# A change to a kernel

A Trainium2 kernel in raw Bass. Each change is traced through the code before it is run; then its result is given, and at the end why.

## The inputs

The reference program's inputs, by name, type and shape:

~~~text
x: float32 [16, 128, 128]
ctx_1024: float32 [16, 128, 128]
L0_xattn_Wq: float32 [128, 128]
L0_xattn_bq: float32 [128]
L0_xattn_Wk: float32 [128, 128]
L0_xattn_bk: float32 [128]
L0_xattn_Wv: float32 [128, 128]
L0_xattn_bv: float32 [128]
L0_xattn_Wo: float32 [128, 128]
L0_xattn_bo: float32 [128]
L0_ffn_Wqkv: float32 [6, 128, 3072]
L0_ffn_q_scale: float32 [6, 64]
L0_ffn_k_scale: float32 [6, 64]
L0_ffn_Wo: float32 [6, 1024, 128]
L0_ffn_ln_g: float32 [6, 128]
L0_ffn_ln_b: float32 [6, 128]
L0_ffn_W1: float32 [6, 128, 682]
L0_ffn_b1: float32 [6, 682]
L0_ffn_W2: float32 [6, 341, 128]
L0_ffn_b2: float32 [6, 128]
L1_xattn_Wq_c: float32 [128, 128]
L1_xattn_bq_c: float32 [128]
L1_xattn_Wk_s: float32 [128, 128]
L1_xattn_bk_s: float32 [128]
L1_xattn_Wv_s: float32 [128, 128]
L1_xattn_bv_s: float32 [128]
L1_xattn_Wq_s: float32 [128, 128]
L1_xattn_bq_s: float32 [128]
L1_xattn_Wk_c: float32 [128, 128]
L1_xattn_bk_c: float32 [128]
L1_xattn_Wv_c: float32 [128, 128]
L1_xattn_bv_c: float32 [128]
L1_xattn_Wg: float32 [128, 256]
L1_xattn_bg: float32 [128]
L1_ffn_wqkv: float32 [2, 128, 1536]
L1_ffn_q_scale: float32 [2, 64]
L1_ffn_k_scale: float32 [2, 64]
L1_ffn_wo: float32 [2, 512, 128]
L1_ffn_ln_g: float32 [2, 128]
L1_ffn_ln_b: float32 [2, 128]
L1_ffn_w1: float32 [2, 128, 682]
L1_ffn_b1: float32 [2, 682]
L1_ffn_w2: float32 [2, 341, 128]
L1_ffn_b2: float32 [2, 128]
~~~

## The kernel

This version passes the check below. Parts that the changes do not touch are left out, as marked.

~~~python
from contextlib import ExitStack
import numpy as np
import concourse.bass as bass
from concourse import mybir
ALU = mybir.AluOpType
ACT = mybir.ActivationFunctionType
F32 = mybir.dt.float32
I32 = mybir.dt.int32
BF16 = mybir.dt.bfloat16
AX = mybir.AxisListType
P = 128
NB = 16
TOK = NB * P
BLK = 512
NBLK = TOK // BLK
HU = 8
DH = 64
XH, XD = 16, 8
HID = int(P * 4 * 2 / 3)
CH = [(0, 128), (128, 128), (256, HID - 256)]
EPS = 1e-5
QK_SCALE = 8.0
MAGIC = float(0x5F3759DF)
MASKED = -1e30
PEEL = 6
def rotary_constants(window):
    half = np.arange(0, DH, 2, dtype=np.float32)
    inv_freq = (1.0 / 10000.0 ** (half / DH)).astype(np.float32)
    t = np.arange(P, dtype=np.float32)
    freqs = t[:, None] * inv_freq[None, :]
    base = (half + np.float32(0.4 * DH)) / np.float32(1.4 * DH)
    power = (t - P // 2) / np.float32(window // 2)
    scale = base[None, :] ** power[:, None]
    two = lambda a: np.concatenate([a, a], -1)
    cos, sin, scale = two(np.cos(freqs)), np.sin(freqs), two(scale)
    sin = np.concatenate([-sin, sin], -1)
    return [a.astype(np.float32) for a in (QK_SCALE * cos * scale, QK_SCALE * sin * scale, cos / scale, sin / scale)]
def mask_constant(window):
    i, j = np.arange(P)[:, None], np.arange(P)[None, :]
    return np.where((i < j) | (i > j + window) | (j < (i // window - 1) * window), np.float32(MASKED), np.float32(0))
class Step:
    def __init__(self, units, base, c, r=None):
        self.units, self.base, self.c, self.r = units, base, c, r
    @property
    def parity(self):
        return self.c % 2
    def has(self, lag):
        return self.r is not None or 0 <= self.c - lag < self.units
    def count(self, lag):
        n = self.c + 1 - lag
        if self.r is not None:
            n = self.r * 2 + n
        return self.base + n
    def unit(self, lag):
        return self.c - lag if self.r is None else self.r * 2 + (self.c - lag)
    def half(self, lag):
        n = self.c - lag
        return (n // 2 if self.r is None else self.r + n // 2), n % 2
    def wait(self, eng, sem, lag):
        if self.has(lag):
            eng.wait_ge(sem, self.count(lag))
def run_steps(eng, units, base, last_lag, step):
    for c in range(PEEL):
        step(Step(units, base, c))
    with eng.Fori(0, (units - PEEL) // 2 - 1) as r:
        for c in (PEEL, PEEL + 1):
            step(Step(units, base, c, r))
    for c in range(units - 2, units + last_lag):
        step(Step(units, base, c))
def build(nc, A, out):
# ... lines 71 to 74 left out
    c_vmask = const("c_vmask", np.tile(np.repeat(np.eye(HU), XD, 1).reshape(1, -1), (P, 1)).astype(np.float32))
    c_head = const("c_head", (np.arange(P)[:, None] // XD == np.arange(XH)[None, :]).astype(np.float32))
    with ExitStack() as ctx:
        sb = lambda name, shape, dt=F32: ctx.enter_context(nc.sbuf_tensor(name, shape, dt))
        sem = lambda name: ctx.enter_context(nc.semaphore(name))
        bank = [ctx.enter_context(nc.psum_tensor(f"bank{i}", [P, BLK], F32)) for i in range(8)]
        bank4 = [b[:].rearrange("p (a n) -> p a n", a=4) for b in bank]
        ident = sb("ident", [P, P])
# ... lines 83 to 110 left out
        big = sb("big", [P, 8 * TOK])
        x_q, x_k, x_v = (big[:, i * TOK:(i + 1) * TOK] for i in range(3))
        xk_s = [big[:, 3 * TOK + i * HU * P:3 * TOK + (i + 1) * HU * P].rearrange("p (h t) -> p h t", h=HU) for i in range(2)]
        xv_s = [big[:, 4 * TOK + i * HU * DH:4 * TOK + (i + 1) * HU * DH].rearrange("p (h t) -> p h t", h=HU) for i in range(2)]
# ... lines 115 to 119 left out
        hs = [sb(f"hs{i}", [P, P]) for i in range(2)]
        hv = [sb(f"hv{i}", [P, P]) for i in range(2)]
        v_s = [sb(f"v_s{i}", [P, HU, DH]) for i in range(2)]
        sq = [sb(f"sq{i}", [P, HU, DH]) for i in range(2)]
        rc = [[sb(f"rc{i}{j}", [P, HU, DH]) for j in range(2)] for i in range(2)]
        rs = [[sb(f"rs{i}{j}", [P, HU, DH]) for j in range(2)] for i in range(2)]
# ... lines 126 to 132 left out
        k_blk = sb("k_blk", [P, 4, 2, P])
        xq_s = [sb(f"xq_s{i}", [P, P]) for i in range(2)]
        nmx = sb("nmx", [P, HU])
        rsum = sb("rsum", [P, HU])
# ... lines 137 to 140 left out
        lt_y = [sb(f"lt_y{i}", [P, NB]) for i in range(3)]
        lt_a = sb("lt_a", [P, NB])
        lt_b = sb("lt_b", [P, NB])
        prob = [sb(f"prob{g}", [P, 4, P]) for g in range(2)]
        prob_t = [sb(f"prob_t{g}", [P, 4, P]) for g in range(2)]
        o_tok = sb("o_tok", [P, HU * DH])
        o_t = sb("o_t", [P, 4, P])
# ... lines 148 to 153 left out
        LN = {n: sem("ln_" + n) for n in "mean cen sq var bc xn aff".split()}
        LNT = [sem(f"lnt{i}") for i in range(11)]
        FF = {n: sem("ff_" + n) for n in "lo hi ag gelu hid y z outer".split()}
        XP = {n: sem("xp_" + n) for n in "q k v qe ke ve bq".split()}
        YP = {n: sem("yp_" + n) for n in "w we qk qke v ve g gd gm sg s mx sh ex rs pt pte o rr on ot ote qs".split()}
        COMMON = "s0 s1 mx0 mx1 ex0 ex1 ri0 ri1 pn0 pn1 pt0 pt1 pe0 pe1 o ote y res".split()
        X0 = {n: sem("x0_" + n) for n in COMMON + "kp qp vp".split()}
        AT = {n: sem("at_" + n) for n in COMMON + "hs hv q k v sqq sqk ve rq rk ssq ssk aq ak mq mk qt kt qte kta ktb rot".split()}
        NT = [sem(f"nt{i}") for i in range(11)]
        NETS = [dict(idx=0, H=16, depth=6, units=32, base0=0, ff0=0, ln0=2, pre="L0_ffn_",
# ... lines 164 to 166 left out
        def batch_of(net_idx, st, lag):
            return st.half(lag)[0] if net_idx == 0 else st.unit(lag)
# ... lines 169 to 185 left out
        def ln_act(act, m):
            for k in range(NBLK):
                b = slice(k * BLK, (k + 1) * BLK)
                act.wait_ge(LN["cen"], m * 4 + (k + 1))
                nc.scalar.activation(dev[:, b], cen[:, b], ACT.Square).then_inc(LN["sq"], 1)
        def ln_dve(dve, m, src, dst, affine):
            for k in range(NBLK):
                b = slice(k * BLK, (k + 1) * BLK)
                dve.wait_ge(LN["mean"], m * 4 + (k + 1))
                nc.vector.tensor_tensor(cen[:, b], src[:, b], bank[k][:], ALU.subtract).then_inc(LN["cen"], 1)
            dve.wait_ge(LN["var"], m + 1)
            var = bank[4][:, 0:2 * NB].rearrange("p (b a) -> p b a", a=2)[:, :, 0]
            nc.vector.tensor_scalar(lt_s[:], var, EPS, None, ALU.add).then_inc(LNT[0], 1)
            dve.wait_ge(LNT[0], m + 1)
            nc.vector.tensor_scalar(lt_y[0][:].bitcast(I32), lt_s[:].bitcast(I32), -0.5, MAGIC, ALU.mult, ALU.add
                                    ).then_inc(LNT[1], 1)
            for n in range(3):
                y, dst_y = lt_y[n], lt_y[n + 1] if n < 2 else rstd
                dve.wait_ge(LNT[3 * n + 1], m + 1)
                nc.vector.scalar_tensor_tensor(out=lt_a[:], in0=y[:], scalar=-0.5, in1=y[:], op0=ALU.mult, op1=ALU.mult
                                               ).then_inc(LNT[3 * n + 2], 1)
                dve.wait_ge(LNT[3 * n + 2], m + 1)
                nc.vector.tensor_tensor(lt_b[:], lt_a[:], lt_s[:], ALU.mult).then_inc(LNT[3 * n + 3], 1)
                dve.wait_ge(LNT[3 * n + 3], m + 1)
                nc.vector.scalar_tensor_tensor(out=dst_y[:], in0=lt_b[:], scalar=1.5, in1=y[:], op0=ALU.add, op1=ALU.mult
                                               ).then_inc(LNT[3 * n + 4], 1)
            for k in range(NBLK):
                b = slice(k * BLK, (k + 1) * BLK)
                dve.wait_ge(LN["bc"], m * 4 + (k + 1))
                nc.vector.tensor_tensor(dst[:, b], cen[:, b], bank[4 + k][:], ALU.mult).then_inc(LN["xn"], 1)
                if affine:
                    dve.wait_ge(LN["xn"], m * 4 + (k + 1))
                    nc.vector.tensor_scalar(dst[:, b], dst[:, b], lnp[:, 0:1], lnp[:, 1:2],
                                            ALU.mult, ALU.add).then_inc(LN["aff"], 1)
        def pe_probs_t(pe, st, S, lc):
            if st.has(lc + 2):
                st.wait(pe, S["pn0"], lc + 2)
                st.wait(pe, S["res"], lc + 3)
                for h in range(4):
                    mm = nc.tensor.transpose(bank4[7][:, h, :], prob[0][:, h, :], ident[:])
                mm.then_inc(S["pt0"], 1)
                st.wait(pe, S["pn1"], lc + 2)
                if S is AT and st.has(lc):
                    st.wait(pe, S["qte"], lc)
                else:
                    st.wait(pe, S["pe1"], lc + 3)
                for h in range(4):
                    mm = nc.tensor.transpose(bank4[5][:, h, :], prob[1][:, h, :], ident[:])
                mm.then_inc(S["pt1"], 1)
        def pe_values(pe, st, S, lc):
            if st.has(lc + 2):
                p = st.half(lc + 2)[1]
                st.wait(pe, S["pe0"], lc + 2)
                if S is AT:
                    st.wait(pe, S["ve"], lc + 2)
                else:
                    st.wait(pe, S["vp"], lc + 2)
                if S is AT and st.has(lc):
                    st.wait(pe, S["kta"], lc)
                    st.wait(pe, S["ktb"], lc)
                else:
                    st.wait(pe, S["ote"], lc + 3)
                for h in range(HU):
                    if h == 4:
                        st.wait(pe, S["pe1"], lc + 2)
                    pt = prob_t[h // 4][:, h % 4, :]
                    if S is AT:
                        a = DH * (h % 2)
                        mm = nc.tensor.matmul(bank4[6][a:a + DH, h // 2, :], v_s[p][:, h, :], pt, start=True, stop=True)
                    else:
                        mm = nc.tensor.matmul(bank4[6][0:DH, 0, :], xv_s[p][:, h, :], pt,
                                              start=(h == 0), stop=(h == HU - 1))
                mm.then_inc(S["o"], 1)
        def pe_project(pe, st, S, lc, net=0):
            if st.has(lc + 2):
                st.wait(pe, S["ote"], lc + 2)
                p = st.half(lc + 2)[1]
                if S is AT:
                    for j in range(4):
                        mm = nc.tensor.matmul(bank4[7][:, 0, :], wo[:, (4 * p if net == 0 else 0) + j, :],
                                              o_t[:, j, :], start=(j == 0), stop=(j == 3))
                else:
                    mm = nc.tensor.matmul(bank4[7][:, 0, :], xwo[:, p, :], o_t[0:DH, 0, :], start=True, stop=True)
                mm.then_inc(S["y"], 1)
        def act_probs_t(act, st, S, lc):
            if st.has(lc + 2):
                for g in range(2):
                    st.wait(act, S["pt%d" % g], lc + 2)
                    st.wait(act, S["o"], lc + 3)
                    nc.scalar.activation(prob_t[g][:], bank4[7 if g == 0 else 5], ACT.Copy).then_inc(S["pe%d" % g], 1)
        def act_outputs(act, st, S, lc):
            if st.has(lc + 2):
                st.wait(act, S["o"], lc + 2)
                st.wait(act, S["y"], lc + 3)
                if S is AT:
                    nc.scalar.activation(o_t[:], bank4[6], ACT.Copy).then_inc(S["ote"], 1)
                else:
                    p = st.half(lc + 2)[1]
                    nc.scalar.activation(o_t[0:DH, 0, :], bank4[6][0:DH, 0, :], ACT.Identity,
                                         bias=xbv[:, p:p + 1]).then_inc(S["ote"], 1)
        def act_exp(act, st, S, lc, g):
            if st.has(lc + 1):
                st.wait(act, S["mx%d" % g], lc + 1)
                st.wait(act, S["pt%d" % g], lc + 2)
                st.wait(act, S["ri%d" % g], lc + 2)
                for h in range(4):
                    ins = nc.scalar.activation(prob[g][:, h, :], bank4[3 + g][:, h, :], ACT.Exp,
                                               bias=nmx[:, 4 * g + h:4 * g + h + 1],
                                               accum_out=rsum[:, 4 * g + h:4 * g + h + 1])
                ins.then_inc(S["ex%d" % g], 1)
        def dve_max(dve, st, S, lc, g):
            if st.has(lc):
                st.wait(dve, S["s%d" % g], lc)
                nc.vector.tensor_reduce(nmx[:, 4 * g:4 * g + 4], bank4[3 + g], AX.X, ALU.max, negate=True
                                        ).then_inc(S["mx%d" % g], 1)
        def dve_rinv(dve, st, S, lc, g):
            if st.has(lc + 1):
                st.wait(dve, S["ex%d" % g], lc + 1)
                st.wait(dve, S["pn%d" % g], lc + 2)
                nc.vector.reciprocal(rinv[:, 4 * g:4 * g + 4], rsum[:, 4 * g:4 * g + 4]).then_inc(S["ri%d" % g], 1)
        def pool_divide(pool, st, S, lc, g):
            if st.has(lc + 1):
                st.wait(pool, S["ri%d" % g], lc + 1)
                nc.gpsimd.tensor_tensor(prob[g][:], prob[g][:],
                                        rinv[:, 4 * g:4 * g + 4].unsqueeze(2).to_broadcast([P, 4, P]),
                                        ALU.mult).then_inc(S["pn%d" % g], 1)
        def dve_residual(dve, st, S, lc, lag, net=0):
            if st.has(lag):
                st.wait(dve, S["y"], lag)
                st.wait(dve, S["res"], lag + 1)
                half = st.half(lag)
                b = batch_of(net, st, lag)
                if S is AT:
                    x = z[:].rearrange("p (b t) -> p b t", b=NB)[:, b, :]
                    nc.vector.tensor_tensor(x, bank4[7][:, 0, :], x, ALU.add).then_inc(S["res"], 1)
                else:
                    x = base_x[:].rearrange("p (b t) -> p b t", b=NB)[:, half[0], :]
                    if half[1] == 0:
                        nc.vector.scalar_tensor_tensor(out=x, in0=bank4[7][:, 0, :], scalar=xb[:, 2:3], in1=x,
                                                       op0=ALU.add, op1=ALU.add).then_inc(S["res"], 1)
                    else:
                        nc.vector.tensor_tensor(x, bank4[7][:, 0, :], x, ALU.add).then_inc(S["res"], 1)
# ... lines 328 to 396 left out
        def _(pe):
# ... lines 398 to 423 left out
            def x0_step(st):
# ... lines 425 to 429 left out
                if st.has(1):
# ... lines 431 to 433 left out
                    for g in range(2):
                        st.wait(pe, X0["ex%d" % g], 2)
                        nc.tensor.matmul(bank[3 + g][:], xq_s[p][:], xk_s[p][:, 4 * g:4 * g + 4, :],
                                         start=True, stop=True).then_inc(X0["s%d" % g], 1)
                pe_project(pe, st, X0, 1)
            run_steps(pe, 32, 0, 3, x0_step)
            def transformer(net):
                ni, units, inner = net["idx"], net["units"], net["H"] * DH
                def steps(base, layer):
                    def step(st):
                        if st.has(2):
                            p = st.half(2)[1]
                            st.wait(pe, AT["mq"], 2)
                            st.wait(pe, AT["pe1"], 5)
                            for j in range(4):
                                mm = nc.tensor.transpose(
                                    bank4[5][:, j, :], rc[0][p][:].rearrange("p h d -> p (h d)")[:, j * P:(j + 1) * P], ident[:])
                            mm.then_inc(AT["qt"], 1)
                            st.wait(pe, AT["mk"], 2)
                            st.wait(pe, AT["ote"], 5)
                            for j in range(4):
                                mm = nc.tensor.transpose(
                                    bank4[6][:, j, :], rc[1][p][:].rearrange("p h d -> p (h d)")[:, j * P:(j + 1) * P], ident[:])
                            mm.then_inc(AT["kt"], 1)
                        pe_probs_t(pe, st, AT, 2)
                        if st.has(0):
                            p = st.parity
                            if st.c == 0 and st.r is None:
                                pe.wait_ge(ld_qkv, (layer + (net["ff0"] + 1)) * 16)
                            st.wait(pe, AT["hs"], 0)
                            o = 512 * p if ni == 0 else 0
                            st.wait(pe, AT["rq"], 1)
                            nc.tensor.matmul(bank[0][:], hs[p][:], wqkv[:, o:o + 512], start=True, stop=True).then_inc(AT["q"], 1)
                            st.wait(pe, AT["rk"], 1)
                            nc.tensor.matmul(bank[1][:], hs[p][:], wqkv[:, inner + o:inner + o + 512], start=True, stop=True).then_inc(AT["k"], 1)
                        if st.has(3):
                            p = st.half(3)[1]
                            o = 2 * inner + (512 * p if ni == 0 else 0)
                            st.wait(pe, AT["hv"], 3)
                            st.wait(pe, AT["ve"], 4)
                            nc.tensor.matmul(bank[2][:], hv[p][:], wqkv[:, o:o + 512], start=True, stop=True).then_inc(AT["v"], 1)
                        pe_values(pe, st, AT, 2)
                        if st.has(2):
                            st.wait(pe, AT["qte"], 2)
                            st.wait(pe, AT["kta"], 2)
                            st.wait(pe, AT["ktb"], 2)
                            for g in range(2):
                                st.wait(pe, AT["ex%d" % g], 3)
                                for j in range(2):
                                    pair = bank[3 + g][:, 256 * j:256 * j + 256]
                                    nc.tensor.matmul(pair, ident_b[:], mask_b[:, ni, 2 * j:2 * j + 2], start=True, stop=False)
                                    mm = nc.tensor.matmul(pair, q_t[:, 2 * g + j, :], k_blk[:, 2 * g + j], start=False, stop=True)
                                mm.then_inc(AT["s%d" % g], 1)
                        if st.c == 4 and st.r is None:
                            pe.wait_ge(ld_wo, (layer + (net["ff0"] + 1)) * 16)
                        pe_project(pe, st, AT, 2, ni)
# ... lines 490 to 495 left out
                    def down(i):
                        k, c = divmod(i, 3)
                        w = CH[c][1]
                        pe.wait_ge(FF["hid"], f * 12 + (i + 1))
                        mm = nc.tensor.matmul(bank[4 + k][:], w2[0:w, c, :], hid[i % 3][0:w, :], start=(c == 0), stop=(c == 2))
                        if c == 2:
                            mm.then_inc(FF["y"], 1)
# ... lines 503 to 552 left out
            with pe.Fori(0, NB // 2) as it:
# ... lines 554 to 559 left out
                mm.then_inc(YP["s"], 1)
                pe.wait_ge(YP["ex"], cnt)
                for i in range(4):
                    mm = nc.tensor.transpose(bank4[4][:, i, :], prob[0][:, i, :], ident[:])
                mm.then_inc(YP["pt"], 1)
                pe.wait_ge(YP["pte"], cnt)
                for j in range(2):
# ... lines 567 to 573 left out
                mm.then_inc(YP["ot"], 1)
            pe.wait_ge(YP["ote"], 16)
            for k in range(NBLK):
                for a in range(2):
# ... lines 578 to 588 left out
        def _(act):
# ... lines 590 to 604 left out
            for k in range(NBLK):
                act.wait_ge(XP["v"], k + 1)
                nc.scalar.activation(x_v[:, k * BLK:(k + 1) * BLK], bank[k][:], ACT.Copy).then_inc(XP["ve"], 1)
            def x0_step(st):
                act_probs_t(act, st, X0, 1)
                act_exp(act, st, X0, 1, 0)
                act_outputs(act, st, X0, 1)
                act_exp(act, st, X0, 1, 1)
            run_steps(act, 32, 0, 3, x0_step)
            def transformer(net):
                ni, units = net["idx"], net["units"]
                def step(st):
                    if st.has(2):
                        st.wait(act, AT["qt"], 2)
                        st.wait(act, AT["s1"], 3)
                        nc.scalar.activation(q_t[:], bank4[5], ACT.Copy).then_inc(AT["qte"], 1)
                        st.wait(act, AT["kt"], 2)
                        nc.scalar.activation(k_blk[0:DH, :, 0, :], bank4[6][0:DH], ACT.Copy).then_inc(AT["kta"], 1)
                    act_probs_t(act, st, AT, 2)
                    act_exp(act, st, AT, 2, 0)
                    act_exp(act, st, AT, 2, 1)
                    act_outputs(act, st, AT, 2)
                    if st.has(0):
                        st.wait(act, AT["q"], 0)
                        st.wait(act, AT["ssq"], 1)
                        nc.scalar.activation(sq[0][:].rearrange("p h d -> p (h d)"), bank[0][:], ACT.Square).then_inc(AT["sqq"], 1)
                        st.wait(act, AT["k"], 0)
                        st.wait(act, AT["ssk"], 1)
                        nc.scalar.activation(sq[1][:].rearrange("p h d -> p (h d)"), bank[1][:], ACT.Square).then_inc(AT["sqk"], 1)
                    if st.has(3):
                        st.wait(act, AT["v"], 3)
                        st.wait(act, AT["o"], 5)
                        nc.scalar.activation(v_s[st.half(3)[1]][:].rearrange("p h d -> p (h d)"), bank[2][:],
                                             ACT.Copy).then_inc(AT["ve"], 1)
                ln_act(act, net["ln0"] - 1)
                with act.Fori(0, net["depth"]) as layer:
                    run_steps(act, units, layer * units + net["base0"], 4, step)
                    f = layer + net["ff0"]
                    act.wait_ge(AT["res"], (layer + 1) * units + net["base0"])
                    zb = z[:].rearrange("p (b t) -> p b t", b=NB)
                    for k in range(NBLK):
                        nc.scalar.activation(shifted[DH:P, 4 * k:4 * k + 4, 1:P], zb[DH:P, 4 * k:4 * k + 4, 0:P - 1],
                                             ACT.Copy).then_inc(FF["hi"], 1)
                    ln_act(act, layer + net["ln0"])
                    act.wait_ge(ld_ff, (f + 1) * 192)
                    for i in range(3 * NBLK):
                        w = CH[i % 3][1]
                        act.wait_ge(FF["ag"], f * 12 + (i + 1))
                        if i >= 2:
                            act.wait_ge(FF["hid"], f * 12 + (i - 1))
                        nc.scalar.activation(gl[i % 2][0:w, :], bank[2 + i % 2][0:w, :], ACT.Gelu,
                                             bias=b1[0:w, 3 + i % 3:4 + i % 3]).then_inc(FF["gelu"], 1)
# ... lines 657 to 659 left out
            for g in range(2):
                act.wait_ge(YP["w"], g + 1)
                nc.scalar.activation(yw[:, 4 * g:4 * g + 4, :], bank4[g], ACT.Copy).then_inc(YP["we"], 1)
            for n in range(16):
                act.wait_ge(YP["qk"], n + 1)
# ... lines 665 to 670 left out
            with act.Fori(0, NB // 2) as it:
                cnt = it + 1
                act.wait_ge(YP["sh"], cnt)
                nc.scalar.activation(prob[0][:], prob[0][:], ACT.Exp, scale=float(1 / np.sqrt(P))).then_inc(YP["ex"], 1)
                act.wait_ge(YP["pt"], cnt)
                nc.scalar.activation(prob_t[0][:], bank4[4], ACT.Copy).then_inc(YP["pte"], 1)
                act.wait_ge(YP["ot"], cnt)
                src = bank4[6].rearrange("p (j a) n -> p j a n", j=2)
                for a in range(2):
                    dst = y_ctx[:, a, :].rearrange("p (i n) -> p i n", i=NB // 2)[:, it, :].rearrange("p (j n) -> p j n", j=2)
                    nc.scalar.activation(dst, src[:, :, a, :], ACT.Identity, bias=yb[:, 4 + a:5 + a]).then_inc(YP["ote"], 1)
            for k in range(NBLK):
                act.wait_ge(YP["g"], k + 1)
# ... lines 684 to 687 left out
        def _(pool):
# ... lines 689 to 714 left out
            def transformer(net):
                ni, units = net["idx"], net["units"]
                def step(st):
                    if st.has(1):
                        p = st.half(1)[1]
                        st.wait(pool, NT[10], 1)
                        for i, (a, m) in enumerate((("aq", "mq"), ("ak", "mk"))):
                            st.wait(pool, AT[a], 1)
                            nc.gpsimd.tensor_tensor(rc[i][p][:], rc[i][p][:],
                                                    rnorm[p][:, HU * i:HU * i + HU].unsqueeze(2).to_broadcast([P, HU, DH]),
                                                    ALU.mult).then_inc(AT[m], 1)
                    for g in range(2):
                        pool_divide(pool, st, AT, 2, g)
                    if st.has(0):
                        p = st.parity
                        for i, (r_, a) in enumerate((("rq", "aq"), ("rk", "ak"))):
                            st.wait(pool, AT[r_], 0)
                            nc.gpsimd.tensor_tensor(rc[i][p][:], rc[i][p][:], rs[i][p][:], ALU.add).then_inc(AT[a], 1)
                with pool.Fori(0, net["depth"]) as layer:
                    run_steps(pool, units, layer * units + net["base0"], 4, step)
            transformer(NETS[0])
            pool.wait_ge(YP["qke"], 16)
            with pool.Fori(0, NB // 2) as it:
                for a in range(2):
                    q = y_qk[:, 2 * a, :].rearrange("p (i n) -> p i n", i=NB // 2)[:, it, :].rearrange("p (j n) -> p j n", j=2)
                    cp = nc.gpsimd.tensor_copy(yq_s[:, :, a, :], q)
                cp.then_inc(YP["qs"], 1)
                pool.wait_ge(YP["s"], it + 1)
            transformer(NETS[1])
        @block.vector
        def _(dve):
# ... lines 746 to 773 left out
            def newton(st, i):
                if not st.has(0):
                    return
                if i > 0:
                    st.wait(dve, NT[i - 1], 0)
                if i == 0:
                    st.wait(dve, AT["ssq"], 0)
                    st.wait(dve, AT["ssk"], 0)
                    ins = nc.vector.tensor_scalar(ssc[:], ss[:], 1e-24, None, ALU.max)
                elif i == 1:
                    ins = nc.vector.tensor_scalar(nt_y[0][:].bitcast(I32), ssc[:].bitcast(I32), -0.5, MAGIC, ALU.mult, ALU.add)
                else:
                    n, part = divmod(i - 2, 3)
                    y = nt_y[n]
                    dst = nt_y[n + 1] if n < 2 else rnorm[st.parity]
                    if part == 0:
                        ins = nc.vector.scalar_tensor_tensor(out=nt_a[:], in0=y[:], scalar=-0.5, in1=y[:],
                                                             op0=ALU.mult, op1=ALU.mult)
                    elif part == 1:
                        ins = nc.vector.tensor_tensor(nt_b[:], nt_a[:], ssc[:], ALU.mult)
                    else:
                        if n == 2:
                            st.wait(dve, AT["mk"], 2)
                        ins = nc.vector.scalar_tensor_tensor(out=dst[:], in0=nt_b[:], scalar=1.5, in1=y[:],
                                                             op0=ALU.add, op1=ALU.mult)
                ins.then_inc(NT[i], 1)
            def rotate(st, i):
                if not st.has(0):
                    return
                p = st.parity
                st.wait(dve, AT["sqq" if i == 0 else "sqk"], 0)
                st.wait(dve, AT["qt" if i == 0 else "kt"], 2)
                src = bank[i][:].rearrange("p (h d) -> p h d", h=HU)
                nc.vector.tensor_tensor(rc[i][p][:], src, rot[:, 2 * i, :].unsqueeze(1).to_broadcast([P, HU, DH]), ALU.mult)
                hd = DH // 2
                for a in range(2):
                    dst = rs[i][p][:, :, a * hd:(a + 1) * hd]
                    ins = nc.vector.tensor_tensor(dst, src[:, :, (1 - a) * hd:(2 - a) * hd],
                                                  rot[:, 2 * i + 1, a * hd:(a + 1) * hd].unsqueeze(1).to_broadcast([P, HU, hd]),
                                                  ALU.mult)
                ins.then_inc(AT["rq" if i == 0 else "rk"], 1)
            def sum_squares(st, i):
                if st.has(0):
                    st.wait(dve, AT["sqq" if i == 0 else "sqk"], 0)
                    nc.vector.tensor_reduce(ss[:, HU * i:HU * i + HU], sq[i][:], AX.X, ALU.add
                                            ).then_inc(AT["ssq" if i == 0 else "ssk"], 1)
            def transformer(net):
                ni, units = net["idx"], net["units"]
                zb = z[:].rearrange("p (b t) -> p b t", b=NB)
                def shift(st, lag, dst, sem_, free, free_lag):
                    if not st.has(lag):
                        return
                    b = batch_of(ni, st, lag)
                    p = (st.c - lag) % 2
                    st.wait(dve, free, free_lag)
                    nc.vector.tensor_scalar(dst[p][0:DH, :], zb[0:DH, b, :], 1.0, None, ALU.mult)
                    nc.vector.tensor_scalar(dst[p][DH:P, 1:P], zb[DH:P, b, 0:P - 1], 1.0, None, ALU.mult
                                            ).then_inc(sem_, 1)
                def step(st):
                    if st.c == 0 and st.r is None:
                        shift(st, 0, hs, AT["hs"], AT["k"], 2)
                    if st.has(2):
                        st.wait(dve, AT["kt"], 2)
                        st.wait(dve, AT["s1"], 3)
                        nc.vector.tensor_copy(k_blk[DH:P, :, 1, :], bank4[6][DH:P]).then_inc(AT["ktb"], 1)
                    shift(st, 2, hv, AT["hv"], AT["v"], 4)
                    dve_rinv(dve, st, AT, 2, 0)
                    dve_rinv(dve, st, AT, 2, 1)
                    rotate(st, 0)
                    sum_squares(st, 0)
                    sum_squares(st, 1)
                    newton(st, 0)
                    rotate(st, 1)
                    newton(st, 1)
                    dve_max(dve, st, AT, 2, 0)
                    newton(st, 2)
                    dve_max(dve, st, AT, 2, 1)
                    newton(st, 3)
                    newton(st, 4)
                    shift(st, -1, hs, AT["hs"], AT["k"], 1)
                    newton(st, 5)
                    newton(st, 6)
                    newton(st, 7)
                    newton(st, 8)
                    dve_residual(dve, st, AT, 2, 4, ni)
                    newton(st, 9)
                    newton(st, 10)
                m0 = net["ln0"] - 1
                ln_dve(dve, m0, base_x, z, False)
                dve.wait_ge(LN["xn"], net["ln0"] * 4)
                with dve.Fori(0, net["depth"]) as layer:
# ... lines 865 to 886 left out
                    def close(k):
                        b = slice(k * BLK, (k + 1) * BLK)
                        dve.wait_ge(FF["y"], f * 4 + (k + 1))
                        nc.vector.scalar_tensor_tensor(out=z[:, b], in0=bank[4 + k][:], scalar=lnp[:, 2:3], in1=z[:, b],
                                                       op0=ALU.add, op1=ALU.add).then_inc(FF["z"], 1)
# ... lines 892 to 901 left out
                for k in range(NBLK):
                    b = slice(k * BLK, (k + 1) * BLK)
                    nc.vector.tensor_tensor(base_x[:, b], base_x[:, b], z[:, b], ALU.add).then_inc(FF["outer"], 1)
            dve.wait_ge(X0["res"], 32)
            transformer(NETS[0])
            dve.wait_ge(FF["outer"], NBLK)
            ln_dve(dve, 8, base_x, z, False)
            with dve.Fori(0, NB // 2) as it:
                cnt = it + 1
                dve.wait_ge(YP["s"], cnt)
                nc.vector.tensor_reduce(nmx[:, 0:4], bank4[3], AX.X, ALU.max).then_inc(YP["mx"], 1)
                dve.wait_ge(YP["mx"], cnt)
                nc.vector.tensor_tensor(prob[0][:], bank4[3], nmx[:, 0:4].unsqueeze(2).to_broadcast([P, 4, P]),
                                        ALU.subtract).then_inc(YP["sh"], 1)
                dve.wait_ge(YP["ex"], cnt)
                nc.vector.tensor_reduce(rsum[:, 0:4], prob[0][:], AX.X, ALU.add).then_inc(YP["rs"], 1)
                dve.wait_ge(YP["rs"], cnt)
                nc.vector.reciprocal(rinv[:, 0:4], rsum[:, 0:4]).then_inc(YP["rr"], 1)
                dve.wait_ge(YP["rr"], cnt)
                dve.wait_ge(YP["o"], cnt)
                nc.vector.tensor_tensor(o_tok[:].rearrange("p (i n) -> p i n", i=4), bank4[5],
                                        rinv[:, 0:4].unsqueeze(2).to_broadcast([P, 4, P]), ALU.mult).then_inc(YP["on"], 1)
            dve.wait_ge(YP["ote"], 16)
            for k in range(NBLK):
                b = slice(k * BLK, (k + 1) * BLK)
# ... lines 927 to 944 left out
_INS = ["x", "ctx_1024"] + ["L0_xattn_" + n for n in "Wq bq Wk bk Wv bv Wo bo".split()] \
# ... lines 946 to 948 left out
def kernel(**inputs):
# ... lines 950 to 953 left out
    for name in _INS:
        a = np.ascontiguousarray(inputs[name])
        arrays[f"in_{name}_dram"] = a
        aps[name] = nc.dram_tensor(f"in_{name}_dram", a.shape, mybir.dt.from_np(a.dtype), kind="ExternalInput").ap()
    out = nc.dram_tensor("out_0_dram", (NB, P, P), F32, kind="ExternalOutput").ap()
# ... lines 959 to 962 left out
~~~

## The check

Each version is built for the chip and then run in the instruction-level simulator with its race detector on. The run must end, and the outputs must be finite and agree with the reference within bounds. A version can fail by a data race, a semaphore race, a deadlock, NaN or inf, wrong values, a read of memory that it has not written, or a refusal by the build. The simulator fills memory that was never written with NaN and refuses most reads of bytes that still belong to an earlier tile. The race detector takes semaphore waits and drains, with what follows from them, as order. Queue order serves between TensorE's matmuls and transposes, except in the row-tile case below; on another engine it does not order a compute instruction's write after an earlier compute instruction's read, whatever the distance. It also counts as data races, when nothing orders them, two engines on one PSUM bank and 32-partition quadrant, reads included; two matmuls from different row tiles of one tiling mode into one bank and quadrant; and two Pool instructions in which different Q7 cores both read or both write the same 16 partitions, the cores being counted from each operand's start partition. A wait on an engine's compute instruction covers its earlier compute instructions. Most reads of SBUF or PSUM bytes last written under another tensor's name are refused, padding included.

## Change 1, to the kernel above

~~~diff
--- before.py
+++ after.py
@@ -141,7 +141,8 @@
         lt_y = [sb(f"lt_y{i}", [P, NB]) for i in range(3)]
         lt_a = sb("lt_a", [P, NB])
         lt_b = sb("lt_b", [P, NB])
-        prob = [sb(f"prob{g}", [P, 4, P]) for g in range(2)]
+        prob = [[sb(f"prob{g}", [P, 4, P])[:] for g in range(2)],
+                [big[:, 6 * TOK + g * BLK:6 * TOK + (g + 1) * BLK].rearrange("p (h t) -> p h t", h=4) for g in range(2)]]
         prob_t = [sb(f"prob_t{g}", [P, 4, P]) for g in range(2)]
         o_tok = sb("o_tok", [P, HU * DH])
         o_t = sb("o_t", [P, 4, P])
@@ -219,18 +220,23 @@
                                             ALU.mult, ALU.add).then_inc(LN["aff"], 1)
         def pe_probs_t(pe, st, S, lc):
             if st.has(lc + 2):
+                p = st.half(lc + 2)[1]
                 st.wait(pe, S["pn0"], lc + 2)
-                st.wait(pe, S["res"], lc + 3)
+                if S is AT and st.has(lc):
+                    st.wait(pe, S["qte"], lc)
+                else:
+                    st.wait(pe, S["pe0"], lc + 3)
                 for h in range(4):
-                    mm = nc.tensor.transpose(bank4[7][:, h, :], prob[0][:, h, :], ident[:])
+                    mm = nc.tensor.transpose(bank4[5][:, h, :], prob[p][0][:, h, :], ident[:])
                 mm.then_inc(S["pt0"], 1)
                 st.wait(pe, S["pn1"], lc + 2)
                 if S is AT and st.has(lc):
-                    st.wait(pe, S["qte"], lc)
+                    st.wait(pe, S["kta"], lc)
+                    st.wait(pe, S["ktb"], lc)
                 else:
                     st.wait(pe, S["pe1"], lc + 3)
                 for h in range(4):
-                    mm = nc.tensor.transpose(bank4[5][:, h, :], prob[1][:, h, :], ident[:])
+                    mm = nc.tensor.transpose(bank4[6][:, h, :], prob[p][1][:, h, :], ident[:])
                 mm.then_inc(S["pt1"], 1)
         def pe_values(pe, st, S, lc):
             if st.has(lc + 2):
@@ -240,20 +246,16 @@
                     st.wait(pe, S["ve"], lc + 2)
                 else:
                     st.wait(pe, S["vp"], lc + 2)
-                if S is AT and st.has(lc):
-                    st.wait(pe, S["kta"], lc)
-                    st.wait(pe, S["ktb"], lc)
-                else:
-                    st.wait(pe, S["ote"], lc + 3)
+                st.wait(pe, S["res"], lc + 3)
                 for h in range(HU):
                     if h == 4:
                         st.wait(pe, S["pe1"], lc + 2)
                     pt = prob_t[h // 4][:, h % 4, :]
                     if S is AT:
                         a = DH * (h % 2)
-                        mm = nc.tensor.matmul(bank4[6][a:a + DH, h // 2, :], v_s[p][:, h, :], pt, start=True, stop=True)
+                        mm = nc.tensor.matmul(bank4[7][a:a + DH, h // 2, :], v_s[p][:, h, :], pt, start=True, stop=True)
                     else:
-                        mm = nc.tensor.matmul(bank4[6][0:DH, 0, :], xv_s[p][:, h, :], pt,
+                        mm = nc.tensor.matmul(bank4[7][0:DH, 0, :], xv_s[p][:, h, :], pt,
                                               start=(h == 0), stop=(h == HU - 1))
                 mm.then_inc(S["o"], 1)
         def pe_project(pe, st, S, lc, net=0):
@@ -272,24 +274,25 @@
                 for g in range(2):
                     st.wait(act, S["pt%d" % g], lc + 2)
                     st.wait(act, S["o"], lc + 3)
-                    nc.scalar.activation(prob_t[g][:], bank4[7 if g == 0 else 5], ACT.Copy).then_inc(S["pe%d" % g], 1)
+                    nc.scalar.activation(prob_t[g][:], bank4[5 + g], ACT.Copy).then_inc(S["pe%d" % g], 1)
         def act_outputs(act, st, S, lc):
             if st.has(lc + 2):
                 st.wait(act, S["o"], lc + 2)
                 st.wait(act, S["y"], lc + 3)
                 if S is AT:
-                    nc.scalar.activation(o_t[:], bank4[6], ACT.Copy).then_inc(S["ote"], 1)
+                    nc.scalar.activation(o_t[:], bank4[7], ACT.Copy).then_inc(S["ote"], 1)
                 else:
                     p = st.half(lc + 2)[1]
-                    nc.scalar.activation(o_t[0:DH, 0, :], bank4[6][0:DH, 0, :], ACT.Identity,
+                    nc.scalar.activation(o_t[0:DH, 0, :], bank4[7][0:DH, 0, :], ACT.Identity,
                                          bias=xbv[:, p:p + 1]).then_inc(S["ote"], 1)
         def act_exp(act, st, S, lc, g):
             if st.has(lc + 1):
                 st.wait(act, S["mx%d" % g], lc + 1)
-                st.wait(act, S["pt%d" % g], lc + 2)
+                p = st.half(lc + 1)[1]
+                st.wait(act, S["pt%d" % g], lc + 3)
                 st.wait(act, S["ri%d" % g], lc + 2)
                 for h in range(4):
-                    ins = nc.scalar.activation(prob[g][:, h, :], bank4[3 + g][:, h, :], ACT.Exp,
+                    ins = nc.scalar.activation(prob[p][g][:, h, :], bank4[3 + g][:, h, :], ACT.Exp,
                                                bias=nmx[:, 4 * g + h:4 * g + h + 1],
                                                accum_out=rsum[:, 4 * g + h:4 * g + h + 1])
                 ins.then_inc(S["ex%d" % g], 1)
@@ -306,7 +309,8 @@
         def pool_divide(pool, st, S, lc, g):
             if st.has(lc + 1):
                 st.wait(pool, S["ri%d" % g], lc + 1)
-                nc.gpsimd.tensor_tensor(prob[g][:], prob[g][:],
+                p = st.half(lc + 1)[1]
+                nc.gpsimd.tensor_tensor(prob[p][g], prob[p][g],
                                         rinv[:, 4 * g:4 * g + 4].unsqueeze(2).to_broadcast([P, 4, P]),
                                         ALU.mult).then_inc(S["pn%d" % g], 1)
         def dve_residual(dve, st, S, lc, lag, net=0):
@@ -444,28 +448,28 @@
                         if st.has(2):
                             p = st.half(2)[1]
                             st.wait(pe, AT["mq"], 2)
-                            st.wait(pe, AT["pe1"], 5)
+                            st.wait(pe, AT["pe0"], 5)
                             for j in range(4):
                                 mm = nc.tensor.transpose(
                                     bank4[5][:, j, :], rc[0][p][:].rearrange("p h d -> p (h d)")[:, j * P:(j + 1) * P], ident[:])
                             mm.then_inc(AT["qt"], 1)
                             st.wait(pe, AT["mk"], 2)
-                            st.wait(pe, AT["ote"], 5)
+                            st.wait(pe, AT["pe1"], 5)
                             for j in range(4):
                                 mm = nc.tensor.transpose(
                                     bank4[6][:, j, :], rc[1][p][:].rearrange("p h d -> p (h d)")[:, j * P:(j + 1) * P], ident[:])
                             mm.then_inc(AT["kt"], 1)
-                        pe_probs_t(pe, st, AT, 2)
                         if st.has(0):
                             p = st.parity
                             if st.c == 0 and st.r is None:
                                 pe.wait_ge(ld_qkv, (layer + (net["ff0"] + 1)) * 16)
                             st.wait(pe, AT["hs"], 0)
                             o = 512 * p if ni == 0 else 0
-                            st.wait(pe, AT["rq"], 1)
+                            st.wait(pe, AT["sqq"], 1)
                             nc.tensor.matmul(bank[0][:], hs[p][:], wqkv[:, o:o + 512], start=True, stop=True).then_inc(AT["q"], 1)
-                            st.wait(pe, AT["rk"], 1)
+                            st.wait(pe, AT["sqk"], 1)
                             nc.tensor.matmul(bank[1][:], hs[p][:], wqkv[:, inner + o:inner + o + 512], start=True, stop=True).then_inc(AT["k"], 1)
+                        pe_probs_t(pe, st, AT, 2)
                         if st.has(3):
                             p = st.half(3)[1]
                             o = 2 * inner + (512 * p if ni == 0 else 0)
@@ -560,7 +564,7 @@
                 mm.then_inc(YP["s"], 1)
                 pe.wait_ge(YP["ex"], cnt)
                 for i in range(4):
-                    mm = nc.tensor.transpose(bank4[4][:, i, :], prob[0][:, i, :], ident[:])
+                    mm = nc.tensor.transpose(bank4[4][:, i, :], prob[0][0][:, i, :], ident[:])
                 mm.then_inc(YP["pt"], 1)
                 pe.wait_ge(YP["pte"], cnt)
                 for j in range(2):
@@ -614,23 +618,24 @@
             def transformer(net):
                 ni, units = net["idx"], net["units"]
                 def step(st):
+                    act_exp(act, st, AT, 2, 0)
                     if st.has(2):
                         st.wait(act, AT["qt"], 2)
                         st.wait(act, AT["s1"], 3)
                         nc.scalar.activation(q_t[:], bank4[5], ACT.Copy).then_inc(AT["qte"], 1)
                         st.wait(act, AT["kt"], 2)
                         nc.scalar.activation(k_blk[0:DH, :, 0, :], bank4[6][0:DH], ACT.Copy).then_inc(AT["kta"], 1)
+                        nc.scalar.activation(k_blk[DH:P, :, 1, :], bank4[6][DH:P], ACT.Copy).then_inc(AT["ktb"], 1)
                     act_probs_t(act, st, AT, 2)
-                    act_exp(act, st, AT, 2, 0)
+                    if st.has(0):
+                        st.wait(act, AT["rq"], 0)
+                        st.wait(act, AT["ssq"], 1)
+                        nc.scalar.activation(sq[0][:].rearrange("p h d -> p (h d)"), bank[0][:], ACT.Square).then_inc(AT["sqq"], 1)
+                        st.wait(act, AT["rk"], 0)
+                        st.wait(act, AT["ssk"], 1)
+                        nc.scalar.activation(sq[1][:].rearrange("p h d -> p (h d)"), bank[1][:], ACT.Square).then_inc(AT["sqk"], 1)
                     act_exp(act, st, AT, 2, 1)
                     act_outputs(act, st, AT, 2)
-                    if st.has(0):
-                        st.wait(act, AT["q"], 0)
-                        st.wait(act, AT["ssq"], 1)
-                        nc.scalar.activation(sq[0][:].rearrange("p h d -> p (h d)"), bank[0][:], ACT.Square).then_inc(AT["sqq"], 1)
-                        st.wait(act, AT["k"], 0)
-                        st.wait(act, AT["ssk"], 1)
-                        nc.scalar.activation(sq[1][:].rearrange("p h d -> p (h d)"), bank[1][:], ACT.Square).then_inc(AT["sqk"], 1)
                     if st.has(3):
                         st.wait(act, AT["v"], 3)
                         st.wait(act, AT["o"], 5)
@@ -671,7 +676,7 @@
             with act.Fori(0, NB // 2) as it:
                 cnt = it + 1
                 act.wait_ge(YP["sh"], cnt)
-                nc.scalar.activation(prob[0][:], prob[0][:], ACT.Exp, scale=float(1 / np.sqrt(P))).then_inc(YP["ex"], 1)
+                nc.scalar.activation(prob[0][0], prob[0][0], ACT.Exp, scale=float(1 / np.sqrt(P))).then_inc(YP["ex"], 1)
                 act.wait_ge(YP["pt"], cnt)
                 nc.scalar.activation(prob_t[0][:], bank4[4], ACT.Copy).then_inc(YP["pte"], 1)
                 act.wait_ge(YP["ot"], cnt)
@@ -723,13 +728,13 @@
                             nc.gpsimd.tensor_tensor(rc[i][p][:], rc[i][p][:],
                                                     rnorm[p][:, HU * i:HU * i + HU].unsqueeze(2).to_broadcast([P, HU, DH]),
                                                     ALU.mult).then_inc(AT[m], 1)
-                    for g in range(2):
-                        pool_divide(pool, st, AT, 2, g)
+                    pool_divide(pool, st, AT, 2, 0)
                     if st.has(0):
                         p = st.parity
                         for i, (r_, a) in enumerate((("rq", "aq"), ("rk", "ak"))):
                             st.wait(pool, AT[r_], 0)
                             nc.gpsimd.tensor_tensor(rc[i][p][:], rc[i][p][:], rs[i][p][:], ALU.add).then_inc(AT[a], 1)
+                    pool_divide(pool, st, AT, 2, 1)
                 with pool.Fori(0, net["depth"]) as layer:
                     run_steps(pool, units, layer * units + net["base0"], 4, step)
             transformer(NETS[0])
@@ -801,7 +806,7 @@
                 if not st.has(0):
                     return
                 p = st.parity
-                st.wait(dve, AT["sqq" if i == 0 else "sqk"], 0)
+                st.wait(dve, AT["q" if i == 0 else "k"], 0)
                 st.wait(dve, AT["qt" if i == 0 else "kt"], 2)
                 src = bank[i][:].rearrange("p (h d) -> p h d", h=HU)
                 nc.vector.tensor_tensor(rc[i][p][:], src, rot[:, 2 * i, :].unsqueeze(1).to_broadcast([P, HU, DH]), ALU.mult)
@@ -832,32 +837,28 @@
                 def step(st):
                     if st.c == 0 and st.r is None:
                         shift(st, 0, hs, AT["hs"], AT["k"], 2)
-                    if st.has(2):
-                        st.wait(dve, AT["kt"], 2)
-                        st.wait(dve, AT["s1"], 3)
-                        nc.vector.tensor_copy(k_blk[DH:P, :, 1, :], bank4[6][DH:P]).then_inc(AT["ktb"], 1)
-                    shift(st, 2, hv, AT["hv"], AT["v"], 4)
                     dve_rinv(dve, st, AT, 2, 0)
-                    dve_rinv(dve, st, AT, 2, 1)
                     rotate(st, 0)
+                    rotate(st, 1)
                     sum_squares(st, 0)
                     sum_squares(st, 1)
                     newton(st, 0)
-                    rotate(st, 1)
                     newton(st, 1)
                     dve_max(dve, st, AT, 2, 0)
                     newton(st, 2)
+                    dve_rinv(dve, st, AT, 2, 1)
+                    newton(st, 3)
+                    shift(st, -1, hs, AT["hs"], AT["k"], 1)
+                    newton(st, 4)
                     dve_max(dve, st, AT, 2, 1)
-                    newton(st, 3)
-                    newton(st, 4)
-                    shift(st, -1, hs, AT["hs"], AT["k"], 1)
                     newton(st, 5)
                     newton(st, 6)
                     newton(st, 7)
+                    shift(st, 2, hv, AT["hv"], AT["v"], 4)
                     newton(st, 8)
-                    dve_residual(dve, st, AT, 2, 4, ni)
                     newton(st, 9)
                     newton(st, 10)
+                    dve_residual(dve, st, AT, 2, 4, ni)
                 m0 = net["ln0"] - 1
                 ln_dve(dve, m0, base_x, z, False)
                 dve.wait_ge(LN["xn"], net["ln0"] * 4)
@@ -911,10 +912,10 @@
                 dve.wait_ge(YP["s"], cnt)
                 nc.vector.tensor_reduce(nmx[:, 0:4], bank4[3], AX.X, ALU.max).then_inc(YP["mx"], 1)
                 dve.wait_ge(YP["mx"], cnt)
-                nc.vector.tensor_tensor(prob[0][:], bank4[3], nmx[:, 0:4].unsqueeze(2).to_broadcast([P, 4, P]),
+                nc.vector.tensor_tensor(prob[0][0], bank4[3], nmx[:, 0:4].unsqueeze(2).to_broadcast([P, 4, P]),
                                         ALU.subtract).then_inc(YP["sh"], 1)
                 dve.wait_ge(YP["ex"], cnt)
-                nc.vector.tensor_reduce(rsum[:, 0:4], prob[0][:], AX.X, ALU.add).then_inc(YP["rs"], 1)
+                nc.vector.tensor_reduce(rsum[:, 0:4], prob[0][0], AX.X, ALU.add).then_inc(YP["rs"], 1)
                 dve.wait_ge(YP["rs"], cnt)
                 nc.vector.reciprocal(rinv[:, 0:4], rsum[:, 0:4]).then_inc(YP["rr"], 1)
                 dve.wait_ge(YP["rr"], cnt)
~~~

### Trace

1. Hunks, in order.
 - `prob` becomes a 2x2 list; set 1 lies in `big` at columns 6*TOK = 12288 to 13311.
 - `pe_probs_t`: banks 7/5 become 5/6; new waits on `qte`, `kta`, `ktb`, `pe0`.
 - `pe_values`: output bank 6 becomes 7; waits on `res`.
 - `act_probs_t`, `act_outputs`: banks follow.
 - `act_exp`: writes `prob[p][g]`; the `pt` lag goes from lc+2 to lc+3.
 - `pool_divide`: the set is chosen by p.
 - PE attention step: `qt` waits `pe0`, `kt` waits `pe1`; q/k move ahead of `pe_probs_t` and wait `sqq`/`sqk` instead of `rq`/`rk`.
 - Y phase: `prob[0][0]` throughout.
 - ACT step: exp 0 first; `ktb` moves to ACT; Squares wait `rq`/`rk` and move earlier.
 - Pool step: divide 1 goes last.
 - `rotate`: waits `q`/`k`.
 - DVE step: reordered, and the `ktb` copy is gone.

2. Set index. Do writer, divider and transposer agree on p? At c=6 in the Fori, `act_exp` with lc=2 uses `half(3)`: n=3, p=1. The transpose of that unit comes at c=7 with `half(4)`: n=3, p=1. `pool_divide` uses `half(3)` too. Peeled steps use (c-lag)%2, and each trip covers two units, so parity is stable. They agree. `prob[0]` holds APs through `[:]`, and `[:, h, :]` works on them.

3. Reuse of a prob set. Exp of unit c-3 overwrites unit c-5's set. `st.wait(act, S["pt%d" % g], lc + 3)` is lag 5, exactly that unit's transposes, which waited `pn` and so cover the Pool read and write. `rsum` is still single: `ri` at lag 4 covers the reciprocal of unit c-4. `rinv` rewrite: `pn` at lag lc+2 = 4 covers the Pool read. `nmx` rewrite by `dve_max` of unit c-2: it waits `s`, whose matmul waits `ex` at lag 3, the last reader. All four hold.

4. Bank 5. Within step c: `qt` of c-2, ACT copy `qte`, then `pt0` of c-4, then ACT `pe0`, then the next `qt`. `qt` waits `pe0` lag 5, the previous step's transposes; `pt0` waits `qte` lag 2. In the tail, c=units+2, `st.has(2)` is false and `pe0` lag 5 (unit units-3) is used. ACT issued `qte` of units-1 before that `pe0` in step units+1, and a wait covers earlier ACT instructions.

5. Bank 6. `kt` waits `pe1` lag 5; `pt1` waits `kta` and `ktb` lag 2. Both readers are now ACT, on [0:64] and [64:128]. `k_blk[DH:P, :, 1, :]` from partition 64 to 64 is a plain ACT copy out of PSUM, legal for that engine. Its overwrite needs PE done with unit c-3: ACT waited `s1` lag 3 just above. The removed DVE block took its own `kt` and `s1` waits with it, and ACT has both.

6. Bank 7. `pe_values` of c-4 waits `res` lag 5, the last DVE read. Then ACT `ote` reads, `pe_project` waits `ote` lag 4 and writes column block 0, DVE reads after `y`. One chain, no two engines at once. In X0 the K=64 `xwo` matmul follows the K=128 values through `ote`, and the next values follow through `res`, so row tiles never overlap.

7. Banks 0 and 1, where DVE and ACT swap order. DVE `rotate` waits `q`; ACT Square waits `rq` lag 0; PE's next q waits `sqq` lag 1. `sqq` completes after `rq`, so both readers are covered. `sq` reuse: `ssq` lag 1 remains. `rc`/`rs` reuse: `qt`/`kt` lag 2, which waited `mq`/`mk` and hence the adds that read `rs`.

8. Same-engine DVE writes after reads. Does `newton(3)` of c+1 overwrite `nt_b` with `newton(10)` of c unordered, or the other scratch likewise? `sum_squares` of c+1 waits `sqq`, which waits `rq` of c+1, a DVE instruction after `newton(10)` of c. That covers it. Within one unit each `NT` wait chains. `ss` is overwritten after DVE itself waited `NT[0]`. `rnorm` waits `mk` lag 2. The late `shift` of `hv` reads z batch b for unit 2b+1 at step 2b+3; the residual of unit 2b writes batch b at step 2b+4 after `y`. PE in that step runs v of 2b+1, after `hv`, before `pe_project`, so `y` covers the read. `hv` reuse: `v` lag 4; `hs` reuse: `k` lag 1.

9. Cycle search in step c (steady).
 - PE `qt`/`kt` need Pool step c-1; q/k need `sqq`/`sqk` of c-1.
 - ACT exp 0 of c-3 needs `mx0` and `pt0` of earlier steps; `qte` needs `qt`.
 - DVE `rinv` 0 needs ex0 of c-3, just issued first; both rotates need q, k, `qt`, `kt`, all before `pe_probs_t` on PE.
 - PE `pt0`, `pt1` need `pn` of c-4, made in Pool step c-1, from `ri` of DVE step c-1.
 - ACT `pe0`, `pe1` need them, then Squares need `rq`, `rk`.
 - PE values needs `pe0`, `pe1`, `ve` of c-4 (ACT step c-1), `res` of c-5 (DVE step c-1).
 - PE s0 needs ex0; DVE `dve_max` 0 follows. PE s1 needs ex1, which ACT issues after Squares, needing only rotates.
 - DVE `rinv` 1 needs ex1 and `pn1` of c-4.
 - ACT `ote` needs o, PE `y` needs `ote`, the residual needs `y`.
 - Pool divide 1 of c-3 needs `ri1`, after its adds, which need only rotates.
 No edge returns. At c=0..3 the lagged parts drop out; c=2 gives the first s, c=3 the first exp. In the tail, c=units+3, unit units-1 finishes values, project and residual from work of the step before.

10. Phase borders. After the last unit, `res` implies `y`, `o`, `pe1`, so banks 5 to 7 are free for feed-forward. Next layer, `hs` of unit 0 follows DVE's close reads of banks 4 to 7, and PE waits `hs`. `sqq`/`sqk` of the last unit are covered through `ssq`, NT and `mq`. The counters keep one incrementing engine each; `ktb` is now only ACT's.

11. X0. With lc=1 the bank 5/6 waits are `pe0`/`pe1` lag 4, the previous unit. Removed `ote` lag lc+3 on values: `res` lag lc+3 implies `y` and `ote`. The order of the calls in the PE and DVE X0 steps is left out; the waits added refer only to the preceding unit, and `pt0` formerly waited `res` of that unit anyway.

12. The new bytes. `x_q`..`x_v` end at 6144, `xk_s` at 8192, `xv_s` at 9216; 12288 is clear of them. Other views of `big` may be in lines 115 to 119, left out. Exp writes all 4x128 columns of each group before Pool reads, and under the name `big`. No SBUF growth. If an FF or LN scratch shares the range, its reads precede `hs` of the next layer. Persistent data there cannot be judged.

13. Weighing. No printed line gives a race, cycle or bad operand. The riskiest access is ACT's exp into the `big` half of `prob`, closed for its own reuse by `pt` at lag lc+3; its remaining exposure is the unseen layout. A pass is forecast, with a race or overwritten data in `big` as the main alternative.

Verdict before the run: it passes the check (chance of passing: 77 in 100).

### Result

The version passed the check.

## Why change 1 passed

A near version deadlocked:

~~~text
DeadlockException: Deadlock detected!
simulate(): machine quiescent with 14 timeline(s) still parked — deadlock:
  Core 0: ACT waits for PE, PE waits for ACT.
  The program has branches, so an instruction said to be still to come may never run.
  Core 0: ACT is stuck at I-3081 (EventSemaphore, just before kernel.py:292): at_pt0 (Sem204) is 0 and must be >= 1. PE I-835 (Matmult, kernel.py:228) would add 1, but comes 3 instructions after I-832, where PE is stuck; 19 more instructions would add to it.
[cut]
~~~

From that version to this one (the hunks that bear on the fault; 3 others are left out):

~~~diff
--- before.py
+++ after.py
@@ -142,5 +142,6 @@
         lt_a = sb("lt_a", [P, NB])
         lt_b = sb("lt_b", [P, NB])
-        prob = [sb(f"prob{g}", [P, 4, P]) for g in range(2)]
+        prob = [[sb(f"prob{g}", [P, 4, P])[:] for g in range(2)],
+                [big[:, 6 * TOK + g * BLK:6 * TOK + (g + 1) * BLK].rearrange("p (h t) -> p h t", h=4) for g in range(2)]]
         prob_t = [sb(f"prob_t{g}", [P, 4, P]) for g in range(2)]
         o_tok = sb("o_tok", [P, HU * DH])
@@ -220,4 +221,5 @@
         def pe_probs_t(pe, st, S, lc):
             if st.has(lc + 2):
+                p = st.half(lc + 2)[1]
                 st.wait(pe, S["pn0"], lc + 2)
                 if S is AT and st.has(lc):
@@ -226,5 +228,5 @@
                     st.wait(pe, S["pe0"], lc + 3)
                 for h in range(4):
-                    mm = nc.tensor.transpose(bank4[5][:, h, :], prob[0][:, h, :], ident[:])
+                    mm = nc.tensor.transpose(bank4[5][:, h, :], prob[p][0][:, h, :], ident[:])
                 mm.then_inc(S["pt0"], 1)
                 st.wait(pe, S["pn1"], lc + 2)
@@ -235,5 +237,5 @@
                     st.wait(pe, S["pe1"], lc + 3)
                 for h in range(4):
-                    mm = nc.tensor.transpose(bank4[6][:, h, :], prob[1][:, h, :], ident[:])
+                    mm = nc.tensor.transpose(bank4[6][:, h, :], prob[p][1][:, h, :], ident[:])
                 mm.then_inc(S["pt1"], 1)
         def pe_values(pe, st, S, lc):
@@ -287,8 +289,9 @@
             if st.has(lc + 1):
                 st.wait(act, S["mx%d" % g], lc + 1)
-                st.wait(act, S["pt%d" % g], lc + 2)
+                p = st.half(lc + 1)[1]
+                st.wait(act, S["pt%d" % g], lc + 3)
                 st.wait(act, S["ri%d" % g], lc + 2)
                 for h in range(4):
-                    ins = nc.scalar.activation(prob[g][:, h, :], bank4[3 + g][:, h, :], ACT.Exp,
+                    ins = nc.scalar.activation(prob[p][g][:, h, :], bank4[3 + g][:, h, :], ACT.Exp,
                                                bias=nmx[:, 4 * g + h:4 * g + h + 1],
                                                accum_out=rsum[:, 4 * g + h:4 * g + h + 1])
@@ -307,5 +310,6 @@
             if st.has(lc + 1):
                 st.wait(pool, S["ri%d" % g], lc + 1)
-                nc.gpsimd.tensor_tensor(prob[g][:], prob[g][:],
+                p = st.half(lc + 1)[1]
+                nc.gpsimd.tensor_tensor(prob[p][g], prob[p][g],
                                         rinv[:, 4 * g:4 * g + 4].unsqueeze(2).to_broadcast([P, 4, P]),
                                         ALU.mult).then_inc(S["pn%d" % g], 1)
~~~

The easiest place to break is `act_exp(act, st, AT, 2, 0)`, now first in the ACT step. What keeps it right is `st.wait(act, S["pt%d" % g], lc + 3)`.

With lc = 2 the near version waited at lag 4. At c = 4 that is `pt0` of unit 0, count 1, matching "at_pt0 (Sem204) is 0 and must be >= 1". PE makes that increment in step 4 itself, and its first group of transposes follows `st.wait(pe, S["qte"], lc)`, unit 2's copy. ACT issues that copy after the exp on which it is stuck. ACT waits for PE and PE for ACT. I-832 is likely the first of the four transposes ending at I-835, and the PE wait likely `qte`; the message does not name it.

At lag 5 the exp needs `pt0` of unit c-5, which PE issues one step earlier. That alone would let exp overwrite probabilities not yet transposed. The second set in `big`, chosen by `st.half(lc + 1)[1]`, makes lag 5 the right release: unit c-3 reuses the set of unit c-5. The divide and the transposes pick the same parity.

The kernel before the change also had lag lc + 2. There exp came after the `qte` copy, and the group 0 transposes waited for `res`, not `qte`.

The rule, that a wait must not need an increment queued behind it, comes from the code and the message.

The trace in hindsight. The forecast was right. Step 9 decided it: exp 0 needs `pt0` "of earlier steps", recounted as unit c-5 in PE step c-1, so no edge returns. Step 3 gave the matching reuse: unit c-3 over unit c-5. Step 9 did not spell out that lag 4 would have closed a cycle through `qte`.

The columns recount: 12288 to 13311, clear of 9216.

Steps 10, 11 and 12 rested partly on left-out lines: the feed-forward, the X0 call order and other views of `big`. The pass settles these for this check: no conflict was found in them. It says nothing about the chip.

To carry over. When a consumer is moved to the front of its engine's step, check that each of its waits is met by an increment that does not itself depend on something later in that same step; if the lag must grow, check that the buffer has a set for each unit then in flight.
